# A change to a kernel

A Trainium2 kernel in Tile for eight cores. Each change is traced through the code before it is run; then its result is given, and at the end why.

## The inputs

From the reference program:

~~~python
kernel_name = 'mk_flamingo_gated_d1_seqx_r4_3ae2ac'
~~~

The reference program's inputs, by name, type and shape, before any split over the cores:

~~~text
x: bfloat16 [8, 512, 256]
ctx_1024: bfloat16 [8, 512, 256]
g_xattn: bfloat16 [1]
g_ffn: bfloat16 [1]
L0_xattn_Wq: bfloat16 [256, 256]
L0_xattn_bq: bfloat16 [256]
L0_xattn_Wk: bfloat16 [256, 256]
L0_xattn_bk: bfloat16 [256]
L0_xattn_Wv: bfloat16 [256, 256]
L0_xattn_bv: bfloat16 [256]
L0_xattn_Wo: bfloat16 [256, 256]
L0_xattn_bo: bfloat16 [256]
L0_ffn_clip_x: bfloat16 [1]
L0_ffn_clip_down: bfloat16 [1]
L0_ffn_w_gate: bfloat16 [704, 256]
L0_ffn_w_up: bfloat16 [704, 256]
L0_ffn_w_down: bfloat16 [256, 704]
~~~

## The kernel

This version passes the check below.

~~~python
import contextlib
import ml_dtypes
import numpy as np
import concourse.bass as bass
import concourse.tile as tile
from concourse import mybir
from concourse.libnrt import CoreAddress, get_dma_mask_from_physical, logical_to_physical_core_id
F32 = mybir.dt.float32
BF16 = mybir.dt.bfloat16
F16 = mybir.dt.float16
I8 = mybir.dt.int8
ALU = mybir.AluOpType
ACT = mybir.ActivationFunctionType
AX = mybir.AxisListType
ENG = mybir.EngineType
MAGIC = 12582912.0
C16 = 1536.0
ALL = ("core_a", "core_b", "hbm")
GRP = [list(range(8))]
def input_shard_spec():
    return {"x": (None, ALL, None), "ctx_1024": (None, ALL, None)}
def kernel(tc, ins, outs):
    nc = tc.nc
    out = outs[0]
    x, ctx = ins["x"], ins["ctx_1024"]
    V, S, G, T = nc.vector, nc.scalar, nc.gpsimd, nc.tensor
    cm = np.zeros((128, 132), np.float32)
    p = np.arange(128)
    cm[:, :128] = np.eye(128)
    cm[:, 128] = (p % 32) < 16
    cm[:, 129] = (p % 32) >= 16
    cm[:, 130] = -cm[:, 129]
    cdram = nc.inline_tensor(cm)
    bdram = nc.inline_tensor(np.eye(128).astype(ml_dtypes.bfloat16))
    es = contextlib.ExitStack()
    with es:
        cp = es.enter_context(tc.sbuf_pool(name="const", bufs=1))
        wp = es.enter_context(tc.sbuf_pool(name="work", bufs=1))
        ps = es.enter_context(tc.psum_pool(name="ps", bufs=1))
        psc_ctx = tc.psum_pool(name="psc", bufs=1)
        psc = psc_ctx.__enter__()
        cx = cp.tile([128, 4, 256], BF16, name="cx")
        xt = cp.tile([128, 4, 256], BF16, name="xt")
        identb = cp.tile([128, 128], BF16, name="identb")
        cst = cp.tile([128, 132], F32, name="cst")
        w_sb = {n: cp.tile([128, 2, 256], BF16, name="w" + n) for n in ("Wq", "Wk", "Wv", "Wo")}
        def ld_w(eng, n):
            eng.dma_start(out=w_sb[n][:], in_=ins["L0_xattn_" + n][:, :].rearrange("(c p) n -> p c n", p=128))
        nc.sync.dma_start(out=cx[:], in_=ctx[:, :, :].flatten().rearrange("(t p d) -> p t d", p=128, d=256))
        nc.scalar.dma_start(out=identb[:], in_=bdram[:])
        ld_w(nc.sync, "Wk")
        nc.sync.dma_start(out=xt[:], in_=x[:, :, :].flatten().rearrange("(t p d) -> p t d", p=128, d=256))
        nc.sync.dma_start(out=cst[:], in_=cdram[:])
        ld_w(nc.sync, "Wq")
        ld_w(nc.sync, "Wv")
        wgu = cp.tile([128, 2, 6, 256], BF16, name="wgu")
        wd = cp.tile([128, 2, 704], BF16, name="wd")
        for i, n in enumerate(("L0_ffn_w_gate", "L0_ffn_w_up")):
            nc.sync.dma_start(out=wgu[:, i, 0:5, :], in_=ins[n][0:640, :].rearrange("(c p) d -> p c d", p=128))
            nc.sync.dma_start(out=wgu[0:64, i, 5, :], in_=ins[n][640:704, :])
        nc.sync.dma_start(out=wd[:], in_=ins["L0_ffn_w_down"][:, :].rearrange("(c p) i -> p c i", p=128))
        ld_w(nc.sync, "Wo")
        bq3 = cp.tile([1, 2, 256], BF16, name="bq3")
        nc.scalar.dma_start(out=bq3[:, 1, :], in_=ins["L0_xattn_bk"][:].unsqueeze(0))
        nc.scalar.dma_start(out=bq3[:, 0, :], in_=ins["L0_xattn_bq"][:].unsqueeze(0))
        bo = cp.tile([128, 256], BF16, name="bo")
        bvb = cp.tile([128, 256], BF16, name="bvb")
        sc4 = cp.tile([128, 4], BF16, name="sc4")
        identf = cst[:, :128]
        identh = cp.tile([128, 128], F16, name="identh")
        one1 = cp.tile([1, 128], BF16, name="one1")
        tbf = cp.tile([128, 256], F32, name="tbf")
        tbh = cp.tile([128, 2, 256], F16, name="tbh")
        th512 = cp.tile([128, 1], F32, name="th512")
        ones16 = cp.tile([128, 1], F16, name="ones16")
        negc = cp.tile([128, 1], F32, name="negc")
        mhalf = cp.tile([128, 4], F32, name="mhalf")
        c16 = cp.tile([128, 1], F32, name="c16")
        dummy = cp.tile([128, 1], F32, name="dummy")
        Qbd = wp.tile([128, 4, 8, 4, 64], F16, name="Qbd")
        wkd = cp.tile([128, 2, 16, 2, 16], BF16, name="wkd")
        wqd = cp.tile([128, 2, 16, 2, 16], BF16, name="wqd")
        bqkd = cp.tile([1, 2, 16, 2, 16], BF16, name="bqkd")
        bqkf = cp.tile([128, 2, 4], F32, name="bqkf")
        front = wp.tile([128, 8192], F16, name="front", tag="E3")
        mKA = front[:, 0:1024].rearrange("p (i k q b) -> p i k q b", i=16, k=2, q=4)
        mKB = front[:, 1024:2048].rearrange("p (i k q b) -> p i k q b", i=16, k=2, q=4)
        xnT = front[:, 2048:4096].rearrange("p (a c t) -> p a c t", a=2, c=2)
        mV = front[0:64, 4096:6144].rearrange("p (b d) -> p b d", b=8)
        KA = wp.tile([128, 8, 16, 2, 4, 8], F16, name="KA")
        KB = wp.tile([128, 8, 16, 2, 4, 8], F16, name="KB")
        Vs = wp.tile([128, 4, 8, 256], F16, name="Vs")
        def dup_w(dst, n, eng):
            for d in range(2):
                eng.tensor_copy(out=dst[:, :, :, d, :], in_=w_sb[n][:].rearrange("p c (h d) -> p c h d", d=16))
        with tc.manual_schedule(engines={ENG.PE, ENG.Activation, ENG.DVE, ENG.Pool}):
            wz = cp.tile([128, 512], BF16, name="wz")
            def warm(n, tag="m"):
                pw = (ps if tag == "m" else psc).tile([128, 512], F32, name="pw", tag=tag, bufs=4 if tag == "m" else 2)
                for _ in range(n):
                    T.matmul(pw[:], lhsT=wz[:, 0:128], rhs=wz[:], start=True, stop=True)
            V.memset(wz[:], 0.0)
            G.memset(negc[:], -3.0)
            G.memset(one1[:], 1.0)
            G.memset(ones16[:], 1.0)
            S.activation(out=dummy[:], in_=negc[:], func=ACT.Exp)
            V.memset(Qbd[:, 0:3], 0.0)
            nc.gpsimd.dma_start(out=bvb[:], in_=ins["L0_xattn_bv"][:].partition_broadcast(128))
            for i, n in enumerate(("g_xattn", "g_ffn", "L0_ffn_clip_x", "L0_ffn_clip_down")):
                nc.gpsimd.dma_start(out=sc4[:, i:i + 1], in_=ins[n][:].partition_broadcast(128))
            nc.gpsimd.dma_start(out=bo[:], in_=ins["L0_xattn_bo"][:].partition_broadcast(128))
            G.memset(mhalf[:], -0.5)
            G.memset(Qbd[:, 3], 0.0)
            G.memset(c16[:], C16)
            warm(7)
            cT = wp.tile([128, 2, 512], BF16, name="cT")
            ptc = []
            for dc in range(2):
                pt = ps.tile([128, 512], BF16, name="ptc", tag="m", bufs=4)
                for t in range(4):
                    T.transpose(pt[:, t * 128:(t + 1) * 128], cx[:, t, dc * 128:(dc + 1) * 128], identb[:])
                ptc.append(pt)
            dup_w(wkd, "Wk", V)
            S.copy(out=cT[:, 0], in_=ptc[0][:])
            V.tensor_copy(out=cT[:, 1], in_=ptc[1][:])
            for d in range(2):
                V.tensor_copy(out=bqkd[:, :, :, d, :], in_=bq3[:, 0:2].rearrange("p c (h d) -> p c h d", d=16))
            pb0 = psc.tile([128, 2, 4], F32, name="pb0", tag="sc", bufs=2)
            for i in range(2):
                for qd in range(4):
                    T.matmul(pb0[:, i, qd:qd + 1], lhsT=bqkd[:, i, qd * 4:qd * 4 + 4].rearrange("p a b c -> p (a b c)"), rhs=one1[:, 0:1], start=True, stop=True)
            V.tensor_copy(out=bqkf[:], in_=pb0[:])
            st1 = wp.tile([128, 4, 6], F32, name="st1")
            mv = wp.tile([128, 4, 2], F32, name="mv1")
            ve1 = wp.tile([128, 4], F32, name="ve1")
            rs = wp.tile([128, 4], F32, name="rs1")
            for t in range(4):
                V.bn_stats(out=st1[:, t, :], in_=xt[:, t, :])
            for t in range(4):
                V.bn_aggr(out=mv[:, t, :], in_=st1[:, t, :])
            V.tensor_scalar(out=ve1[:], in0=mv[:, :, 1], scalar1=1e-5, scalar2=None, op0=ALU.add)
            for t in range(4):
                G.tensor_tensor(out=rs[:, t:t + 1], in0=ve1[:, t:t + 1], in1=mhalf[:, t:t + 1], op=ALU.pow)
            bqs = cp.tile([128, 4], F32, name="bqs")
            for qd in range(4):
                pk = ps.tile([128, 8, 2, 2, 16], F32, name="pk", tag="m", bufs=4)
                for dc in range(2):
                    T.matmul(pk[:], lhsT=wkd[:, dc, qd * 4:qd * 4 + 4].rearrange("p a b c -> p (a b c)"), rhs=cT[:, dc, :], start=dc == 0, stop=dc == 1)
                for kp, m_ in enumerate((mKA, mKB)):
                    S.activation(out=m_[:, :, :, qd, :].rearrange("p i k b -> p b k i"), in_=pk[:, :, kp], func=ACT.Identity, bias=bqkf[:, 1, qd:qd + 1])
            V.tensor_scalar(out=bqs[:], in0=bqkf[:, 0, :], scalar1=0.25, scalar2=None, op0=ALU.mult)
            ccm = tc.collective(replica_groups=GRP, shared_outs=[KA[:], KB[:], Vs[:]], sems=3)
            cc = ccm.__enter__()
            flat = "p r i k q b -> p r (i k q b)"
            for K_, m_, sem in ((KA, mKA, cc.sems[0]), (KB, mKB, cc.sems[1])):
                inc = cc.remote_dma_broadcast_einops(K_[:].rearrange(flat), m_.rearrange("p i k q b -> p (i k q b)"), remote_sem=sem, repeat="R p f -> S p R f")
                cc.wait_inc(sem, inc, acquire=[K_[:]])
            xn = wp.tile([128, 4, 256], F32, name="xn")
            for t in range(4):
                V.tensor_scalar(out=xn[:, t, :], in0=xt[:, t, :], scalar1=mv[:, t, 0:1], scalar2=rs[:, t:t + 1],
                                op0=ALU.subtract, op1=ALU.mult)
            dup_w(wqd, "Wq", G)
            warm(3)
            pts = [ps.tile([128, 512], F32, name="pt", tag="m", bufs=4) for dc in range(2)]
            for t in range(4):
                for dc in range(2):
                    T.transpose(pts[dc][:, t * 128:(t + 1) * 128], xn[:, t, dc * 128:(dc + 1) * 128], identf)
            for dc in range(2):
                S.copy(out=xnT[:, 0, dc, :], in_=pts[dc][:])
                V.tensor_tensor(out=xnT[:, 1, dc, :], in0=pts[dc][:], in1=xnT[:, 0, dc, :], op=ALU.subtract)
            warm(2)
            V.tensor_copy(out=identh[:], in_=identf)
            th = cp.tile([128, 4], F32, name="th")
            S.activation(out=th[:, 0:2], in_=sc4[:, 0:2], func=ACT.Tanh)
            S.activation(out=th[:, 2:4], in_=sc4[:, 2:4], func=ACT.Tanh, scale=0.5)
            pqs = []
            for qd in range(4):
                pq = ps.tile([128, 512], F32, name="pq", tag="m", bufs=4)
                n = 0
                for hl in range(2):
                    for dc in range(2):
                        T.matmul(pq[:], lhsT=wqd[:, dc, qd * 4:qd * 4 + 4].rearrange("p a b c -> p (a b c)"), rhs=xnT[:, hl, dc, :], start=n == 0, stop=n == 3)
                        n += 1
                pqs.append(pq)
            def q1(qd):
                qh = front[:, 6144 + 512 * (qd % 2):6656 + 512 * (qd % 2)]
                tq_ = wp.tile([128, 512], F32, name="qt", tag="qf", bufs=2)
                S.activation(out=qh, in_=pqs[qd][:], func=ACT.Identity, scale=0.25, bias=bqs[:, qd:qd + 1])
                G.tensor_scalar(out=tq_[:], in0=qh, scalar1=cst[:, 130:131], scalar2=bqs[:, qd:qd + 1], op0=ALU.mult, op1=ALU.add)
                return tq_
            def q2(qd, tq_):
                qs = front[:, 7168 + 512 * (qd % 2):7680 + 512 * (qd % 2)]
                V.scalar_tensor_tensor(out=qs, in0=pqs[qd][:], scalar=0.25, in1=tq_[:], op0=ALU.mult, op1=ALU.add)
                for hh in range(4):
                    o = Qbd[32 * hh:32 * hh + 32, qd, :, hh, :]
                    i_ = qs[32 * hh:32 * hh + 32, :].rearrange("p (b q) -> p b q", b=8)
                    if hh == 3:
                        S.copy(out=o, in_=i_)
                    else:
                        (G if hh == 2 else V).tensor_copy(out=o, in_=i_)
            t0_ = q1(0)
            t1_ = q1(1)
            q2(0, t0_)
            t0_ = q1(2)
            q2(1, t1_)
            t1_ = q1(3)
            q2(2, t0_)
            q2(3, t1_)
            def vproj(i):
                pv = ps.tile([128, 256], F32, name="pv", tag="m", bufs=4)
                for dc in range(2):
                    T.matmul(pv[:], lhsT=cT[:, dc, i * 128:i * 128 + 128], rhs=w_sb["Wv"][:, dc, :], start=dc == 0, stop=dc == 1)
                for j in range(2):
                    V.tensor_tensor(out=mV[:, 2 * i + j, :], in0=pv[64 * j:64 * j + 64, :], in1=bvb[64 * j:64 * j + 64, :], op=ALU.add)
            def vsend():
                inc = 0
                for kc in range(4):
                    inc += cc.remote_dma_broadcast_einops(Vs[:, kc].rearrange("p b d -> p (b d)"), mV[kc * 16:kc * 16 + 16].rearrange("p b d -> p (b d)"),
                                                          remote_sem=cc.sems[2], repeat="R p f -> S (R p) f")
                cc.wait_inc(cc.sems[2], inc, acquire=[Vs[:]])
                ccm.__exit__(None, None, None)
            V.tensor_scalar(out=th512[:], in0=th[:, 0:1], scalar1=512.0, scalar2=None, op0=ALU.mult)
            sg = cp.tile([128, 2], F32, name="sg")
            V.tensor_scalar(out=sg[:], in0=th[:, 2:4], scalar1=1.0, scalar2=0.5 / 127.0, op0=ALU.add, op1=ALU.mult)
            nsg = cp.tile([128, 1], F32, name="nsg")
            V.tensor_scalar(out=nsg[:], in0=sg[:, 0:1], scalar1=-1.0, scalar2=None, op0=ALU.mult)
            def kview(kc, qd, b):
                return (KA, KB)[kc // 2][:, :, :, kc % 2, qd, b].rearrange("p r i -> p (r i)")
            E = [wp.tile([128, 8, 1024], F16, name=f"E{kc}") for kc in range(4)]
            rr = wp.tile([128, 4, 64], F32, name="rr")
            rb = wp.tile([128, 4, 1, 64], F16, name="rb")
            am = wp.tile([128, 14], F32, name="am")
            ainv = wp.tile([128, 14], F32, name="ainv")
            wo_par = cp.tile([128, 2, 2, 256], BF16, name="wo_par")
            pS = {}
            def scores(s):
                kc, b = divmod(s, 8)
                pe = psc.tile([128, 1024], F32, name="pe", tag="sc", bufs=2)
                for qd in range(4):
                    if s == 0:
                        warm(4 if qd < 2 else 3)
                    T.matmul(pe[:, qd * 256:(qd + 1) * 256], lhsT=kview(kc, qd, b),
                             rhs=Qbd[:, qd, b].rearrange("p a q -> p (a q)"), start=True, stop=True)
                w = 512 if s == 31 else 1024
                for o in range(0, 1024, w):
                    S.activation(out=E[kc][:, b, o:o + w], in_=pe[:, o:o + w], func=ACT.Exp, bias=negc[:])
            def pre(eng, kc, b):
                pp = wp.tile([128, 1024], F16, name="pp", bufs=2)
                eng.tensor_tensor(out=pp[:], in0=E[kc][:, b], in1=E[kc][:, b + 1], op=ALU.add)
                return pp[:]
            def sums(kc, src, first=False, last=False):
                if first:
                    pS[kc] = ps.tile([128, 64], F32, name="pS", tag="m", bufs=4)
                for g in range(16):
                    T.matmul(pS[kc][:], lhsT=identh[:], rhs=src[:, g * 64:(g + 1) * 64], start=first and g == 0, stop=last and g == 15)
            po2 = {}
            def av(kc, b):
                if b // 2 not in po2:
                    po2[b // 2] = ps.tile([128, 2, 2, 2, 64], F32, name="po", tag="m", bufs=4)
                po = po2[b // 2]
                for half in range(2):
                    for j in range(4):
                        hp = half * 4 + j
                        T.matmul(po[32 * j:32 * j + 32, half, :, b % 2, :], lhsT=Vs[:, kc, b, 32 * hp:32 * hp + 32],
                                 rhs=E[kc][:, b, hp * 128:hp * 128 + 128],
                                 start=kc == 0 and b % 2 == 0 and half == 0,
                                 stop=kc == 3 and b % 2 == 1 and half == 1, tile_position=(0, 32 * j))
            def recips(kc):
                V.reciprocal(out=rr[:, kc], in_=pS[kc][:])
                V.tensor_scalar(out=rb[:, kc, 0, :], in0=rr[:, kc], scalar1=th512[:], scalar2=None, op0=ALU.mult)
            def mult(eng, kc, b):
                ev = E[kc][:, b].rearrange("p (g q) -> p g q", q=64)
                eng.tensor_tensor(out=ev, in0=ev, in1=rb[:, kc].to_broadcast([128, 16, 64]), op=ALU.mult)
            okh = wp.tile([128, 4, 64], F16, name="okh")
            cnt = wp.tile([128, 2], F16, name="cnt")
            okn = wp.tile([1, 1], mybir.dt.int32, name="okn")
            def guard(k0, k1):
                V.tensor_scalar(out=okh[:, k0:k1], in0=rr[:, k0:k1], scalar1=1.0 / 6.0e4, scalar2=None, op0=ALU.is_ge)
                V.scalar_tensor_tensor(out=okh[:, k0:k1], in0=rr[:, k0:k1], scalar=50.0, in1=okh[:, k0:k1], op0=ALU.is_le, op1=ALU.mult,
                                       accum_out=cnt[:, k0 // 3:k0 // 3 + 1])
            def wquant(i, c):
                if i < 2:
                    tq = wp.tile([128, 256], F16, name="tq", bufs=2)
                    src, sc = wgu[:, i, c, :], ainv[:, i * 6 + c:i * 6 + c + 1]
                else:
                    tq = wp.tile([128, 704], F16, name="tq2")
                    src, sc = wd[:, c, :], ainv[:, 12 + c:13 + c]
                G.tensor_scalar(out=tq[:], in0=src, scalar1=sc, scalar2=C16, op0=ALU.mult, op1=ALU.add)
                G.tensor_scalar(out=src, in0=tq[:], scalar1=1.0, scalar2=-C16, op0=ALU.mult, op1=ALU.add)
            def bias_prep():
                G.tensor_scalar(out=tbf[:], in0=bo[:], scalar1=th[:, 0:1], scalar2=0.0, op0=ALU.mult, op1=ALU.add)
                G.tensor_copy(out=tbh[:, 0, :], in_=tbf[:])
                G.tensor_tensor(out=tbh[:, 1, :], in0=tbf[:], in1=tbh[:, 0, :], op=ALU.subtract)
            wjobs = [(i, c) for i in range(2) for c in range(6)] + [(2, 0), (2, 1)]
            pend = {}
            EARLY = {18: (0, 0), 20: (0, 2), 23: (1, 0), 26: (1, 2), 28: (2, 0), 31: (2, 2)}
            G.memset(wgu[64:128, :, 5, :], 0.0)
            for s in range(32):
                kc, b = divmod(s, 8)
                scores(s)
                if s < 4:
                    vproj(s)
                if b in (5, 6):
                    sums(kc, pend[kc, 2 * b - 10], first=b == 5)
                elif kc and b == 0:
                    sums(kc - 1, pend[kc - 1, 4])
                elif kc and b == 1:
                    sums(kc - 1, pend[kc - 1, 6], last=True)
                if s in (0, 5, 12):
                    i0, i1, w_ = {0: (0, 6, wgu[:, 0]), 5: (6, 12, wgu[:, 1]), 12: (12, 14, wd[:])}[s]
                    V.tensor_reduce(out=am[:, i0:i1], in_=w_, axis=AX.X, op=ALU.max, apply_absolute_value=True)
                    V.tensor_scalar(out=am[:, i0:i1], in0=am[:, i0:i1], scalar1=1e-30, scalar2=1.0 / 127.0, op0=ALU.max, op1=ALU.mult)
                    V.reciprocal(out=ainv[:, i0:i1], in_=am[:, i0:i1])
                elif s == 7:
                    for par in range(2):
                        V.tensor_scalar(out=wo_par[:, par], in0=w_sb["Wo"][:], scalar1=cst[:, 128 + par:129 + par], scalar2=None, op0=ALU.mult)
                if kc and b == 0:
                    pend[kc - 1, 6] = pre(V, kc - 1, 6)
                if b == 4:
                    pend[kc, 2] = pre(V, kc, 2)
                if b == 6:
                    pend[kc, 4] = pre(V, kc, 4)
                if kc and b == 2:
                    recips(kc - 1)
                if 10 <= s < 18:
                    mult(V, 0, s - 10)
                elif 18 <= s < 24:
                    mult(V, 1, s - 18)
                elif 26 <= s < 32:
                    mult(V, 2, s - 26)
                if s == 29:
                    guard(0, 3)
                if s in EARLY:
                    kc_, b_ = EARLY[s]
                    av(kc_, b_)
                    av(kc_, b_ + 1)
                if s == 0:
                    bias_prep()
                if s == 4:
                    vsend()
                if b == 2:
                    pend[kc, 0] = pre(G, kc, 0)
                elif s in (19, 21):
                    mult(G, 1, 6 + (s == 21))
                elif s in (27, 29):
                    mult(G, 2, 6 + (s == 29))
                elif wjobs and s >= 3:
                    wquant(*wjobs.pop(0))
            assert not wjobs, wjobs
            wguT = wp.tile([128, 2, 2, 640], BF16, name="wguT")
            wmix = wp.tile([128, 2, 2, 64], BF16, name="wmix")
            wdT = wp.tile([128, 6, 256], BF16, name="wdT")
            def wguT_make(i):
                for dc in range(2):
                    pt = ps1.tile([128, 1024], BF16, name="ptw", tag="s1", bufs=4)
                    for c in range(6):
                        T.transpose(pt[:, c * 128:(c + 1) * 128], wgu[:, i, c, dc * 128:(dc + 1) * 128], identb[:])
                    (V.tensor_copy if dc else S.copy)(out=wguT[:, i, dc], in_=pt[:, 0:640])
                    (V.tensor_copy if dc else S.copy)(out=wmix[:, dc, i], in_=pt[:, 640:704])
            def wdT_make(ic):
                n = 128 if ic < 5 else 64
                pt = ps.tile([128, 256], BF16, name="ptd", tag="m", bufs=4)
                for c in range(2):
                    T.transpose(pt[:n, c * 128:(c + 1) * 128], wd[:, c, ic * 128:ic * 128 + n], identb[:])
                S.copy(out=wdT[:n, ic, :], in_=pt[:n, :])
            sums(3, pend[3, 4])
            sums(3, E[3][:, 6])
            sums(3, E[3][:, 7], last=True)
            recips(3)
            guard(3, 4)
            mult(V, 3, 0)
            mult(G, 3, 2)
            rest = [(kc, b) for b in range(4, 8) for kc in range(3)]
            for a_ in rest:
                av(*a_)
            pf = psc.tile([1, 1], F32, name="pf", tag="sc", bufs=2)
            for i in range(2):
                T.matmul(pf[:], lhsT=cnt[:, i:i + 1], rhs=ones16[:], start=i == 0, stop=i == 1)
            S.copy(out=okn[:], in_=pf[:])
            mult(V, 3, 1)
            NB = 3
            warm(3, "sc")
            OT = wp.tile([128, 2, 4, 2, 2, 128], F16, name="OT")
            xc = wp.tile([128, 4, 256], F32, name="xc")
            x1 = xc
            xn2 = wp.tile([128, 4, 256], F32, name="xn2", tag="xn")
            mxr = wp.tile([128, 4], F32, name="mxr")
            mx4 = wp.tile([128, 4], F32, name="mx4")
            st2 = wp.tile([128, 4, 6], F32, name="st2")
            mv2 = wp.tile([128, 4, 2], F32, name="mv2")
            ve2 = wp.tile([128, 4], F32, name="ve2")
            rs2 = wp.tile([128, 4], F32, name="rs2")
            py = {}
            px2 = {}
            def exact_softmax():
                mx5 = wp.tile([128, 5, 64], F32, name="mx5", tag="cT")
                mxp = mx5[:, 4]
                sd = xn2
                def rescore(kc, b):
                    pe = psc.tile([128, 1024], F32, name="pe", tag="sc", bufs=2)
                    for qd in range(4):
                        T.matmul(pe[:, qd * 256:(qd + 1) * 256],
                                 lhsT=(KA, KB)[kc // 2][:, :, :, kc % 2, qd, bass.ds(b, 1)].rearrange("p r i o -> p (r i o)"),
                                 rhs=Qbd[:, qd, bass.ds(b, 1)].rearrange("p o a q -> p (o a q)"), start=True, stop=True)
                    return pe
                V.memset(mx5[:], -3.0e38)
                with tc.For_i(0, 16, hint_engines=()) as i_:
                        b = i_ % 8
                        for kc in range(4):
                            pe = rescore(kc, b)
                            V.tensor_reduce(out=mxp, in_=pe[:].rearrange("p (g q) -> p q g", q=64), axis=AX.X, op=ALU.max)
                            V.tensor_tensor(out=mx5[:, kc], in0=mx5[:, kc], in1=mxp, op=ALU.max)
                            V.tensor_tensor(out=sd[:].rearrange("p t (g q) -> p (t g) q", q=64), in0=pe[:].rearrange("p (g q) -> p g q", q=64),
                                            in1=mx5[:, kc].unsqueeze(1).to_broadcast([128, 16, 64]), op=ALU.subtract)
                            S.activation(out=E[kc][:, bass.ds(b, 1)].rearrange("p o f -> p (o f)"), in_=sd[:].rearrange("p t d -> p (t d)"), func=ACT.Exp)
                for kc in range(4):
                    V.tensor_reduce(out=mxp, in_=E[kc][:].rearrange("p b (g q) -> p q b g", q=64), axis=AX.XY, op=ALU.add)
                    V.reciprocal(out=rr[:, kc], in_=mxp)
                    V.tensor_scalar(out=rb[:, kc, 0, :], in0=rr[:, kc], scalar1=th512[:], scalar2=None, op0=ALU.mult)
                    nb = 8 if kc < 3 else NB
                    e_ = E[kc][:, 0:nb].rearrange("p b (g q) -> p (b g) q", q=64)
                    V.tensor_tensor(out=e_, in0=e_, in1=rb[:, kc].to_broadcast([128, nb * 16, 64]), op=ALU.mult)
                osb = KA[:].rearrange("p r i k q b -> p (r i k q b)").bitcast(F32)[:, 0:2048].rearrange("p (b h r q) -> p b h r q", b=8, h=2, r=2)
                with tc.For_i(0, 8, hint_engines=()) as b:
                    pd = psc.tile([128, 2, 512], F32, name="pe", tag="sc", bufs=2)
                    for half in range(2):
                        for kc in range(3):
                            T.matmul(pd[:, half, :], lhsT=Vs[:, kc, bass.ds(b, 1), half * 128:half * 128 + 128].rearrange("p o d -> p (o d)"),
                                     rhs=E[kc][:, bass.ds(b, 1), half * 512:half * 512 + 512].rearrange("p o f -> p (o f)"), start=kc == 0, stop=kc == 2)
                        for j in range(4):
                            V.tensor_copy(out=osb[32 * j:32 * j + 32, bass.ds(b, 1), half].rearrange("p o r q -> p (o r q)"), in_=pd[32 * j:32 * j + 32, half, j * 128:j * 128 + 128])
                for bp in range(4):
                    for half in range(2):
                        V.tensor_copy(out=po2[bp][:, half].rearrange("p r b q -> p b r q"), in_=osb[:, 2 * bp:2 * bp + 2, half])
            flag = nc.values_load(okn[:])
            with tc.If(flag < 128 * 256):
                exact_softmax()
            psc_ctx.__exit__(None, None, None)
            ps1 = es.enter_context(tc.psum_pool(name="ps1", bufs=1, reuse_waits="tile"))
            def pin(bp):
                return po2[bp][:].rearrange("p h r b q -> p (h r b q)")
            def ohl(hl, bp):
                return OT[:, hl, bp].rearrange("p h r q -> p (h r q)")
            def o_hi(bp):
                S.activation(out=ohl(0, bp), in_=pin(bp), func=ACT.Copy, scale=1.0 / 512)
            def o_lo(bp):
                V.scalar_tensor_tensor(out=ohl(1, bp), in0=pin(bp), scalar=1.0 / 512, in1=ohl(0, bp), op0=ALU.mult, op1=ALU.subtract)
            def wo_pre(bp):
                py[bp] = ps1.tile([128, 256], F32, name="py", tag="s1", bufs=4)[:]
                T.matmul(py[bp], lhsT=identb[:], rhs=xt[:, bp, :], start=True, stop=False)
                for hl in range(2):
                    T.matmul(py[bp], lhsT=identh[:], rhs=tbh[:, hl, :], start=False, stop=False)
            def wo(bp):
                for hl in range(2):
                    for half in range(2):
                        for par in range(2):
                            T.matmul(py[bp], lhsT=OT[:, hl, bp, half, par, :], rhs=wo_par[:, par, half, :],
                                     start=False, stop=hl + half + par == 3)
            def ln2a(t):
                V.bn_stats(out=st2[:, t, :], in_=py[t])
                V.bn_aggr(out=mv2[:, t, :], in_=st2[:, t, :])
                V.tensor_scalar(out=ve2[:, t:t + 1], in0=mv2[:, t, 1:2], scalar1=1e-5, scalar2=None, op0=ALU.add)
                G.tensor_tensor(out=rs2[:, t:t + 1], in0=ve2[:, t:t + 1], in1=mhalf[:, t:t + 1], op=ALU.pow)
                S.activation(out=xc[:, t, :], in_=py[t], func=ACT.Identity, scale=-1.0, bias=mv2[:, t, 0:1])
            def ln2b(t):
                V.tensor_reduce(out=mxr[:, t:t + 1], in_=xc[:, t, :], axis=AX.X, op=ALU.max, apply_absolute_value=True)
            def ln2c(t):
                G.tensor_scalar(out=xn2[:, t, :], in0=xc[:, t, :], scalar1=rs2[:, t:t + 1], scalar2=0.0, op0=ALU.mult, op1=ALU.add)
                for dc in range(2):
                    if t == 0:
                        px2[dc] = ps.tile([128, 512], F32, name="px2", tag="m", bufs=4)
                    T.transpose(px2[dc][:, t * 128:(t + 1) * 128], xn2[:, t, dc * 128:(dc + 1) * 128], identf)
            for b in range(NB, 7):
                mult(V, 3, b)
            mult(G, 3, 7)
            wo_pre(0)
            wo_pre(1)
            for bp in range(4):
                av(3, 2 * bp)
                av(3, 2 * bp + 1)
                o_hi(bp)
                o_lo(bp)
            wo_pre(2)
            wo(0)
            wo_pre(3)
            wo(1)
            ln2a(0)
            wo(2)
            ln2a(1)
            ln2b(0)
            wo(3)
            ln2a(2)
            ln2b(1)
            ln2c(0)
            ln2c(1)
            ln2a(3)
            ln2b(2)
            ln2b(3)
            V.tensor_tensor(out=mx4[:], in0=mxr[:], in1=rs2[:], op=ALU.mult)
            wguT_make(0)
            def allmax(part, n, nm):
                g8 = wp.tile([128, 8, n], F32, name="g8" + nm)
                with tc.collective(replica_groups=GRP, shared_outs=[g8[:]], sems=1) as cc:
                    (recv,) = cc.sems
                    inc = cc.remote_dma_broadcast_einops(g8[:], part, remote_sem=recv, repeat="R p f -> S p R f")
                    if nm == "x":
                        during_x()
                    cc.wait_inc(recv, inc, acquire=[g8[:]])
                m1 = wp.tile([128, 1], F32, name="m1" + nm)
                V.tensor_reduce(out=m1[:], in_=g8[:].rearrange("p r f -> p (r f)"), axis=AX.X, op=ALU.max)
                pm = ps.tile([128, 128], F32, name="pm" + nm, tag="m", bufs=4)
                T.matmul(pm[:], lhsT=m1[:].to_broadcast([128, 128]), rhs=identf, start=True, stop=True)
                m2 = wp.tile([128, 1], F32, name="m2" + nm)
                V.tensor_reduce(out=m2[:], in_=pm[:], axis=AX.X, op=ALU.max)
                return m2
            def during_x():
                ln2c(2)
                ln2c(3)
                wguT_make(1)
                S.activation(out=dummy[:], in_=negc[:], func=ACT.Silu)
                warm(2)
            gx = allmax(mx4[:], 4, "x")
            for t in range(4):
                G.tensor_scalar(out=xc[:, t, :], in0=xc[:, t, :], scalar1=-1.0, scalar2=mv2[:, t, 0:1], op0=ALU.mult, op1=ALU.add)
            eva = wp.tile([128, 4, 8, 256], BF16, name="eva", tag="KA")
            ev = [eva[:, t] for t in range(4)]
            G.memset(eva[:].rearrange("p t r d -> p (t r d)").bitcast(F32), 0.0)
            sx = wp.tile([128, 1], F32, name="sx")
            V.tensor_scalar(out=sx[:], in0=gx[:], scalar1=1e-30, scalar2=nsg[:], op0=ALU.max, op1=ALU.mult)
            isx = wp.tile([128, 1], F32, name="isx")
            V.reciprocal(out=isx[:], in_=sx[:])
            xq = [wp.tile([128, 512], F16, name=f"xq{dc}") for dc in range(2)]
            xq8 = wp.tile([128, 2, 512], I8, name="xq8", tag="E0")
            warm(4)
            V.tensor_scalar(out=xq8[:, 0], in0=px2[0][:], scalar1=isx[:], scalar2=None, op0=ALU.mult)
            S.activation(out=xq8[:, 1], in_=px2[1][:], func=ACT.Copy, scale=isx[:])
            for dc in range(2):
                V.tensor_copy(out=xq[dc][:], in_=xq8[:, dc])
            sgu = wp.tile([128, 12], F32, name="sgu")
            V.tensor_scalar(out=sgu[:], in0=am[:, 0:12], scalar1=sx[:], scalar2=-1.0, op0=ALU.mult, op1=ALU.mult)
            h = wp.tile([128, 6, 512], F32, name="h", tag="E1")
            hm = wp.tile([128, 6], F32, name="hm")
            G.memset(hm[:], 0.0)
            G.memset(h[64:128, 5, :], 0.0)
            swdB = wp.tile([128, 256], F32, name="swdB")
            for ic in range(6):
                pl, tg = (ps1, "s1") if ic % 2 == 0 else (ps, "m")
                pg = [pl.tile([128, 512], F32, name="pg", tag=tg, bufs=4)[:] for _ in range(2 if ic < 5 else 1)]
                for i in range(len(pg)):
                    for dc in range(2):
                        w_ = wguT[:, i, dc, ic * 128:ic * 128 + 128] if ic < 5 else wmix[:, dc].rearrange("p i c -> p (i c)")
                        T.matmul(pg[i], lhsT=w_, rhs=xq[dc][:], start=dc == 0, stop=dc == 1)
                n = 128 if ic < 5 else 64
                up = pg[1] if ic < 5 else pg[0][64:128]
                sl = wp.tile([128, 512], F32, name="sl", tag="qf", bufs=2)
                S.activation(out=sl[:n], in_=pg[0][:n, :], func=ACT.Silu, scale=sgu[:n, ic:ic + 1])
                if ic in (0, 2):
                    us = wp.tile([128, 512], F32, name="us", tag="pp", bufs=2)
                    S.activation(out=us[:], in_=up, func=ACT.Copy, scale=sgu[:, 6 + ic:7 + ic])
                    G.tensor_tensor(out=h[:, ic, :], in0=us[:], in1=sl[:], op=ALU.mult)
                else:
                    V.scalar_tensor_tensor(out=h[:n, ic, :], in0=up, scalar=sgu[:n, 6 + ic:7 + ic], in1=sl[:n],
                                           op0=ALU.mult, op1=ALU.mult)
                for k in {1: (1, 0), 3: (3, 2), 4: (4,), 5: (5,)}.get(ic, ()):
                    m = 128 if k < 5 else 64
                    V.tensor_reduce(out=hm[:m, k:k + 1], in_=h[:m, k, :], axis=AX.X, op=ALU.max, apply_absolute_value=True)
            pb = ps.tile([128, 256], F32, name="pb", tag="m", bufs=4)
            for c in range(2):
                T.matmul(pb[:, c * 128:(c + 1) * 128], lhsT=am[:, 12 + c:13 + c].to_broadcast([128, 128]), rhs=identf, start=True, stop=True)
            V.tensor_scalar(out=swdB[:], in0=pb[:], scalar1=th[:, 1:2], scalar2=None, op0=ALU.mult)
            for ic in range(6):
                wdT_make(ic)
            gh = allmax(hm[:], 6, "h")
            warm(5)
            sh = wp.tile([128, 1], F32, name="sh")
            V.tensor_scalar(out=sh[:], in0=gh[:], scalar1=1e-30, scalar2=sg[:, 1:2], op0=ALU.max, op1=ALU.mult)
            ish = wp.tile([128, 1], F32, name="ish")
            V.reciprocal(out=ish[:], in_=sh[:])
            mine = [wp.tile([128, 256], BF16, name=f"mine{t}", tag=("tq2", "cT", "xq0", "xq1")[t]) for t in range(4)]
            hqa = wp.tile([128, 4, 6, 128], F16, name="hqa", tag="E2")
            hq8 = wp.tile([128, 4, 6, 128], I8, name="hq8", tag="E3")
            def hq1(t):
                hv = h[:, :, t * 128:(t + 1) * 128]
                if t in (0, 2):
                    V.tensor_scalar(out=hq8[:, t], in0=hv, scalar1=ish[:], scalar2=None, op0=ALU.mult)
                else:
                    S.activation(out=hq8[:, t], in_=hv, func=ACT.Copy, scale=ish[:])
            def hq2(t):
                V.tensor_copy(out=hqa[:, t], in_=hq8[:, t])
                pd = ps.tile([128, 256], F32, name="pd", tag="m", bufs=4)
                for ic in range(6):
                    n = 128 if ic < 5 else 64
                    T.matmul(pd[:], lhsT=hqa[:n, t, ic, :], rhs=wdT[:n, ic, :], start=ic == 0, stop=ic == 5)
                return pd
            def fin(t, pd):
                td = wp.tile([128, 256], F32, name="td", bufs=2)
                V.scalar_tensor_tensor(out=td[:], in0=pd[:], scalar=sh[:], in1=swdB[:], op0=ALU.mult, op1=ALU.mult)
                V.tensor_tensor(out=mine[t][:], in0=td[:], in1=x1[:, t, :], op=ALU.add)
            pds = {}
            hq1(1)
            hq1(3)
            hq1(0)
            pds[0] = hq2(0)
            hq1(2)
            pds[1] = hq2(1)
            pds[2] = hq2(2)
            fin(0, pds[0])
            pds[3] = hq2(3)
            fin(1, pds[1])
            fin(2, pds[2])
            fin(3, pds[3])
        with tc.collective(replica_groups=GRP, shared_outs=[eva[:]], sems=4) as cc:
            for arm in tc.SwitchCoreId([ENG.Pool], n=128):
                rank = arm.logical % 8
                phys = [logical_to_physical_core_id(arm.logical - rank + r, arm.node_id_4) for r in range(8)]
                root = CoreAddress.from_physical(phys[0])
                if True:
                    mask = get_dma_mask_from_physical(int(arm) % 128, phys[0])
                    for t in range(4):
                        cc.remote_dma(ev[t][:, rank, :], mine[t][:], remote_sem=cc.sems[t], pid=root.pnc, routing_id=root.rid, dma_engine_mask=mask)
                if not rank:
                    cc.wait_entry_barrier(synchronizes=[eva[:]])
                    inc = sum(bin(get_dma_mask_from_physical(phys[r], phys[0])).count("1") for r in range(8))
                    for t in range(4):
                        cc.wait_inc(cc.sems[t], inc, acquire=[ev[t]])
        ov = out[:, :, :].rearrange("(t c) (r q) d -> c t q r d", c=2, r=8)
        for t in range(4):
            for c in range(2):
                eng = nc.sync if c else nc.scalar
                eng.dma_start(out=ov[c, t], in_=ev[t][64 * c:64 * c + 64, :, :])
~~~

## The check

Each version is built for the chip and then run in the instruction-level simulator with its race detector on. The run must end, and the outputs must be finite and agree with the reference within bounds. A version can fail by a data race, a semaphore race, a deadlock, NaN or inf, wrong values, a read of memory that it has not written, or a refusal by the build. The simulator fills memory that was never written with NaN and refuses most reads of bytes that still belong to an earlier tile. Tile gives a tile its slot at its first write; tiles of one tag take their slots in the order in which the code first writes them, while other ready work may be reordered; a deadlock over slots is found when the kernel is built.

## Change 1, to the kernel above

~~~diff
--- before.py
+++ after.py
@@ -222,8 +222,10 @@
             V.tensor_scalar(out=th512[:], in0=th[:, 0:1], scalar1=512.0, scalar2=None, op0=ALU.mult)
             sg = cp.tile([128, 2], F32, name="sg")
             V.tensor_scalar(out=sg[:], in0=th[:, 2:4], scalar1=1.0, scalar2=0.5 / 127.0, op0=ALU.add, op1=ALU.mult)
-            nsg = cp.tile([128, 1], F32, name="nsg")
-            V.tensor_scalar(out=nsg[:], in0=sg[:, 0:1], scalar1=-1.0, scalar2=None, op0=ALU.mult)
+            idx_ = cp.tile([128, 128], F32, name="idx_")
+            idh_ = cp.tile([128, 128], F32, name="idh_")
+            V.tensor_scalar(out=idx_[:], in0=identf, scalar1=sg[:, 0:1], scalar2=-1.0, op0=ALU.mult, op1=ALU.mult)
+            V.tensor_scalar(out=idh_[:], in0=identf, scalar1=sg[:, 1:2], scalar2=None, op0=ALU.mult)
             def kview(kc, qd, b):
                 return (KA, KB)[kc // 2][:, :, :, kc % 2, qd, b].rearrange("p r i -> p (r i)")
             E = [wp.tile([128, 8, 1024], F16, name=f"E{kc}") for kc in range(4)]
@@ -496,7 +498,7 @@
             ln2a(3)
             ln2b(2)
             ln2b(3)
-            V.tensor_tensor(out=mx4[:], in0=mxr[:], in1=rs2[:], op=ALU.mult)
+            V.scalar_tensor_tensor(out=mx4[:], in0=mxr[:], scalar=1e-30, in1=rs2[:], op0=ALU.max, op1=ALU.mult)
             wguT_make(0)
             def allmax(part, n, nm):
                 g8 = wp.tile([128, 8, n], F32, name="g8" + nm)
@@ -509,9 +511,9 @@
                 m1 = wp.tile([128, 1], F32, name="m1" + nm)
                 V.tensor_reduce(out=m1[:], in_=g8[:].rearrange("p r f -> p (r f)"), axis=AX.X, op=ALU.max)
                 pm = ps.tile([128, 128], F32, name="pm" + nm, tag="m", bufs=4)
-                T.matmul(pm[:], lhsT=m1[:].to_broadcast([128, 128]), rhs=identf, start=True, stop=True)
+                T.matmul(pm[:], lhsT=m1[:].to_broadcast([128, 128]), rhs=(idx_ if nm == "x" else idh_)[:], start=True, stop=True)
                 m2 = wp.tile([128, 1], F32, name="m2" + nm)
-                V.tensor_reduce(out=m2[:], in_=pm[:], axis=AX.X, op=ALU.max)
+                V.tensor_reduce(out=m2[:], in_=pm[:], axis=AX.X, op=ALU.min if nm == "x" else ALU.max)
                 return m2
             def during_x():
                 ln2c(2)
@@ -519,14 +521,12 @@
                 wguT_make(1)
                 S.activation(out=dummy[:], in_=negc[:], func=ACT.Silu)
                 warm(2)
-            gx = allmax(mx4[:], 4, "x")
+            sx = allmax(mx4[:], 4, "x")
             for t in range(4):
                 G.tensor_scalar(out=xc[:, t, :], in0=xc[:, t, :], scalar1=-1.0, scalar2=mv2[:, t, 0:1], op0=ALU.mult, op1=ALU.add)
             eva = wp.tile([128, 4, 8, 256], BF16, name="eva", tag="KA")
             ev = [eva[:, t] for t in range(4)]
             G.memset(eva[:].rearrange("p t r d -> p (t r d)").bitcast(F32), 0.0)
-            sx = wp.tile([128, 1], F32, name="sx")
-            V.tensor_scalar(out=sx[:], in0=gx[:], scalar1=1e-30, scalar2=nsg[:], op0=ALU.max, op1=ALU.mult)
             isx = wp.tile([128, 1], F32, name="isx")
             V.reciprocal(out=isx[:], in_=sx[:])
             xq = [wp.tile([128, 512], F16, name=f"xq{dc}") for dc in range(2)]
@@ -540,7 +540,7 @@
             V.tensor_scalar(out=sgu[:], in0=am[:, 0:12], scalar1=sx[:], scalar2=-1.0, op0=ALU.mult, op1=ALU.mult)
             h = wp.tile([128, 6, 512], F32, name="h", tag="E1")
             hm = wp.tile([128, 6], F32, name="hm")
-            G.memset(hm[:], 0.0)
+            G.memset(hm[:], 1e-30)
             G.memset(h[64:128, 5, :], 0.0)
             swdB = wp.tile([128, 256], F32, name="swdB")
             for ic in range(6):
@@ -570,43 +570,48 @@
             V.tensor_scalar(out=swdB[:], in0=pb[:], scalar1=th[:, 1:2], scalar2=None, op0=ALU.mult)
             for ic in range(6):
                 wdT_make(ic)
-            gh = allmax(hm[:], 6, "h")
-            warm(5)
-            sh = wp.tile([128, 1], F32, name="sh")
-            V.tensor_scalar(out=sh[:], in0=gh[:], scalar1=1e-30, scalar2=sg[:, 1:2], op0=ALU.max, op1=ALU.mult)
+            warm(8)
+            sh = allmax(hm[:], 6, "h")
+            warm(3)
             ish = wp.tile([128, 1], F32, name="ish")
             V.reciprocal(out=ish[:], in_=sh[:])
             mine = [wp.tile([128, 256], BF16, name=f"mine{t}", tag=("tq2", "cT", "xq0", "xq1")[t]) for t in range(4)]
             hqa = wp.tile([128, 4, 6, 128], F16, name="hqa", tag="E2")
             hq8 = wp.tile([128, 4, 6, 128], I8, name="hq8", tag="E3")
-            def hq1(t):
-                hv = h[:, :, t * 128:(t + 1) * 128]
-                if t in (0, 2):
-                    V.tensor_scalar(out=hq8[:, t], in0=hv, scalar1=ish[:], scalar2=None, op0=ALU.mult)
+            def q8(eng, t, i0=0, i1=6):
+                hv = h[:, i0:i1, t * 128:(t + 1) * 128]
+                if eng is S:
+                    S.activation(out=hq8[:, t, i0:i1], in_=hv, func=ACT.Copy, scale=ish[:])
                 else:
-                    S.activation(out=hq8[:, t], in_=hv, func=ACT.Copy, scale=ish[:])
-            def hq2(t):
-                V.tensor_copy(out=hqa[:, t], in_=hq8[:, t])
-                pd = ps.tile([128, 256], F32, name="pd", tag="m", bufs=4)
+                    eng.tensor_scalar(out=hq8[:, t, i0:i1], in0=hv, scalar1=ish[:], scalar2=None, op0=ALU.mult)
+            def c8(eng, t, i0=0, i1=6):
+                (S.copy if eng is S else eng.tensor_copy)(out=hqa[:, t, i0:i1], in_=hq8[:, t, i0:i1])
+            def ffn2(t):
+                pds[t] = pd = ps.tile([128, 256], F32, name="pd", tag="m", bufs=4)
                 for ic in range(6):
                     n = 128 if ic < 5 else 64
                     T.matmul(pd[:], lhsT=hqa[:n, t, ic, :], rhs=wdT[:n, ic, :], start=ic == 0, stop=ic == 5)
-                return pd
             def fin(t, pd):
                 td = wp.tile([128, 256], F32, name="td", bufs=2)
                 V.scalar_tensor_tensor(out=td[:], in0=pd[:], scalar=sh[:], in1=swdB[:], op0=ALU.mult, op1=ALU.mult)
                 V.tensor_tensor(out=mine[t][:], in0=td[:], in1=x1[:, t, :], op=ALU.add)
             pds = {}
-            hq1(1)
-            hq1(3)
-            hq1(0)
-            pds[0] = hq2(0)
-            hq1(2)
-            pds[1] = hq2(1)
-            pds[2] = hq2(2)
+            q8(V, 0, 0, 3)
+            q8(S, 0, 3, 6)
+            c8(V, 0, 0, 3)
+            c8(V, 0, 3, 6)
+            ffn2(0)
+            q8(S, 1)
+            q8(S, 3)
+            q8(V, 2)
+            c8(G, 1)
+            ffn2(1)
             fin(0, pds[0])
-            pds[3] = hq2(3)
+            c8(V, 2)
+            c8(S, 3)
+            ffn2(2)
             fin(1, pds[1])
+            ffn2(3)
             fin(2, pds[2])
             fin(3, pds[3])
         with tc.collective(replica_groups=GRP, shared_outs=[eva[:]], sems=4) as cc:
@@ -614,17 +619,19 @@
                 rank = arm.logical % 8
                 phys = [logical_to_physical_core_id(arm.logical - rank + r, arm.node_id_4) for r in range(8)]
                 root = CoreAddress.from_physical(phys[0])
-                if True:
+                if rank:
                     mask = get_dma_mask_from_physical(int(arm) % 128, phys[0])
                     for t in range(4):
                         cc.remote_dma(ev[t][:, rank, :], mine[t][:], remote_sem=cc.sems[t], pid=root.pnc, routing_id=root.rid, dma_engine_mask=mask)
                 if not rank:
                     cc.wait_entry_barrier(synchronizes=[eva[:]])
-                    inc = sum(bin(get_dma_mask_from_physical(phys[r], phys[0])).count("1") for r in range(8))
+                    inc = sum(bin(get_dma_mask_from_physical(phys[r], phys[0])).count("1") for r in range(1, 8))
                     for t in range(4):
                         cc.wait_inc(cc.sems[t], inc, acquire=[ev[t]])
+        for t in range(4):
+            nc.sync.dma_start(out=out[2 * t:2 * t + 2, 0:64, :], in_=mine[t][:].rearrange("(c q) d -> c q d", c=2))
         ov = out[:, :, :].rearrange("(t c) (r q) d -> c t q r d", c=2, r=8)
         for t in range(4):
             for c in range(2):
                 eng = nc.sync if c else nc.scalar
-                eng.dma_start(out=ov[c, t], in_=ev[t][64 * c:64 * c + 64, :, :])
+                eng.dma_start(out=ov[c, t][:, 1:8, :], in_=ev[t][64 * c:64 * c + 64, 1:8, :])
~~~

### Trace

1. The diff, in order.
- `nsg` goes; `idx_` and `idh_`, both [128,128] F32, join `cp`.
- `mx4` becomes one `scalar_tensor_tensor` with a floor of 1e-30.
- In `allmax` the matmul's `rhs` becomes `idx_` or `idh_`, and the "x" reduce becomes a min.
- `gx` and the old `sx` tile give way to `sx = allmax(...)`.
- `hm` is filled with 1e-30.
- `gh` and the old `sh` go; `warm(8)` and `warm(3)` replace `warm(5)`.
- `hq1`/`hq2` become `q8`/`c8`/`ffn2`, over `hq8` (tag E3), `hqa` (E2) and `pd` (PSUM tag "m", 4 buffers).
- Rank 0 no longer sends to itself; `inc` sums ranks 1 to 7.
- Four new DMAs write `out[2*t:2*t+2, 0:64, :]` from `mine[t]`; the `ev` stores shrink to r = 1:8.

2. Who writes the new matrices? `idx_ = identf * sg[:,0:1] * -1.0` and `idh_ = identf * sg[:,1:2]` run on VectorE, after the `sg` instruction. `identf` is a view of `cst`, which `nc.sync` loads. A [P,1] scalar and an immediate is also the form of `sgu`. Both tiles are fully written before `allmax`, and no line still names `nsg`, `gx` or `gh`. Legal and defined.

3. Space, in bytes per partition, rounding to 32. `cp` before the change: inputs and weights through `sc4` about 20,032; `identh` to `dummy` about 2,752; `wkd`, `wqd`, `bqkd` 6,144; `wz`, `wo_par` and small tiles about 3,232. That is about 32,160. `wp`: `Qbd` 16,384; E0 to E3 65,536; KA, KB, Vs 49,152; `cT` 2,048; `xn` 4,096; `qf` 4,096; `pp` 4,096; `wguT`, `wmix`, `wdT` 8,704; `OT` 8,192; `xc` 4,096; `td` 2,048; `xq` 2,048; the rest about 6,800. That is about 177,300. The growth is 1,024 - 32 for `nsg` - 64 for `sx` and `sh`, so about 210,400. About 2,500 bytes remain.

4. Does the scale keep its value and sign? In `pm`, entry (i,j) = sum over k of m1[k] * idx_[k,j] = -sg0 * m1[j], since `sg` is equal on all partitions. The min over j is -sg0 * max(m1), what the old `gx * nsg` gave. `xc` is stored as mean minus y, so a negative `isx` still restores the sign, and `sgu` still multiplies by -1.0. For "h", `idh_` with max gives sg1 * max, the old `sh`. The scaling now takes place in the fp32 matmul; the rounding shift is tiny.

5. Can a scale be zero and give inf? For x, `mx4 = max(mxr, 1e-30) * rs2`, and `rs2` is positive. For h, the six `tensor_reduce` lines overwrite columns 0 to 4 on all rows and column 5 on rows 0:64. Rows 64:128 of column 5 keep 1e-30, so the global max is at least 1e-30. The reciprocals stay finite.

6. The two `warm` calls: each opens one `pw` tile of tag "m" with no reader. Before `warm(8)` the slots hold `pb` and `ptd` tiles, whose readers are the VectorE `swdB` and the ScalarE copies. Those readers wait on nothing later on TensorE. Then come `pmh`, `pw` and four `pd`. `pmh` is read by the VectorE reduce ahead of every `fin`. With four slots, `pd[3]` can need at most the slots of `pw` or `pm`, both already freed.

7. The tail, engine by engine.
- VectorE: `q8` 0 (0:3), `c8` 0 (0:3), `c8` 0 (3:6), `q8` 2, fin 0, `c8` 2, fin 1, fin 2, fin 3.
- ScalarE: `q8` 0 (3:6), `q8` 1, `q8` 3, `c8` 3.
- GpSimd: `c8` 1.
- TensorE: ffn2 0, 1, 2, 3.

Does any wait point forward? `c8(V,0,3,6)` waits for the first ScalarE item. ffn2(1) waits for GpSimd, which waits for ScalarE's second. fin(1) waits for ffn2(1), and ffn2(2) waits for `c8(V,2)`, which precedes fin(1). ffn2(3) waits for `c8(S,3)`. There is no cycle.

8. Are all of `hq8` and `hqa` written before being read? t=0: both halves of each. t=1: `q8(S,1)`, `c8(G,1)`. t=2: VectorE twice. t=3: ScalarE twice. Each covers ic 0:6. Rows 64:128 of `h[:,5]` come from the memset. GpSimd's new copy is SBUF to SBUF, so no PSUM operand reaches it. `pds = {}` runs before the first `ffn2` call. Each `pd` is a separate live tile, so a VectorE read of `pd[0]` does not share a bank with ffn2(1).

9. The semaphores. Ranks 1 to 7 each issue four `remote_dma`, one per `cc.sems[t]`, with a mask from their core to the root. Rank 0 waits on the sum of bits for r in `range(1, 8)`. Removed sender and removed term match. Rank 0 still calls `wait_entry_barrier(synchronizes=[eva[:]])` and has no other send that needs one. Each t has its own semaphore and one threshold.

10. Does the output stay covered? Before, slot r=0 of rank 0 came through `ev[t][:,0,:]`. Now `mine[t]` row p = 64c + q goes to batch 2t + c, sequence q. The input load puts flat row 128t + p in partition p, and each core holds 64 sequence rows, so this is batch 2t + p//64, row p%64. For t=0: partitions 0-63 to batch 0, 64-127 to batch 1; for t=3: batches 6 and 7. The `ev` stores cover rows 64:512. The regions are disjoint, and all of `mine` is written by `fin`. Other ranks put their own rows where zeros stood; the lines that read the result are left out, but the old zeros on those ranks could not have been a full answer.

11. The SBUF side of that DMA: `mine[t][:].rearrange("(c q) d -> c q d", c=2)` has dims of 64 partitions x 2, then 1 partition x 64, then 256 elements. The Trainium skill's DMA page warns that a non-leading dim stepping whole partitions builds and runs but mis-addresses, since the partition comes from dim 0 only. Read that way, the second dim would run 64 * 512 bytes along one partition, outside `mine`. Unlike its example `(k p) f -> p k f`, this split keeps partition order: 64 x 2 and 1 x 64 fold back into one dim of 128 partitions. Whether the builder folds it, or the simulator indexes it flat, is not in the printed lines. The danger stays open; nothing printed shows that it fires.

12. Weighing. The scale, floors, schedule, slots, space and semaphore counts all close. The riskiest new access is the split-partition read of `mine[t]`; its 128 rows, in order, are those that `fin` writes with `out=mine[t][:]`, which closes it for flat addressing only. Under the stricter addressing it would be a read outside the tile. The forecast is a pass, with that one doubt.

Verdict before the run: it passes the check (chance of passing: 66 in 100).

### Result

The version read memory that it had not written, or went out of bounds.

~~~text
concourse.bass_interp.WorkerFailure: Worker process crashed during simulation: 1 (exit code 1), 2 (exit code 1), 3 (exit code 1), 4 (exit code 1), 5 (exit code 1), 6 (exit code 1), 7 (exit code 1), 8 (exit code 1)
Worker 1 raised ValueError: mine0_1672: access pattern [[16384, 2], [1, 16384]] at element offset 0, with 2-byte elements, spans bytes [0, 32768) of each partition, counted from the tensor's first byte there, but the tensor's bytes there are [0, 512). On trn2 a run past the end does not wrap into the next partition: it lands on whatever is allocated after the tensor in the same one. Keep the access inside the tensor, or allocate one tensor that covers the whole range
(The other workers' errors are in this exception's `raised`, and on stderr.)
~~~

## Trying a fix

Step 11 found this fault. `mine[t][:].rearrange("(c q) d -> c q d", c=2)` leads with 2 partitions 64 rows apart, 64 * 256 = 16384 elements, and then runs 16384 elements, 32768 bytes, inside each partition of `mine0`, whose bytes there end at 512. All four stores share the slip, so the split of partitions must leave the SBUF side.

~~~diff
--- before.py
+++ after.py
@@ -630,5 +630,6 @@
                         cc.wait_inc(cc.sems[t], inc, acquire=[ev[t]])
         for t in range(4):
-            nc.sync.dma_start(out=out[2 * t:2 * t + 2, 0:64, :], in_=mine[t][:].rearrange("(c q) d -> c q d", c=2))
+            for c in range(2):
+                nc.sync.dma_start(out=out[2 * t + c, 0:64, :], in_=mine[t][64 * c:64 * c + 64, :])
         ov = out[:, :, :].rearrange("(t c) (r q) d -> c t q r d", c=2, r=8)
         for t in range(4):
~~~

Each store now reads 64 partitions of 256 elements and writes a [64, 256] block of batch 2t + c, the same rows as before, disjoint from the `ev` stores over rows 64:512. The store count rises from four to eight; no tile or semaphore total of the collective changes. The run stopped before this read ended, so a fault in the sends to rank 0, the barrier or the values could still be hidden; steps 8 and 9 found none. Chance of passing: 85 in 100.

The patched version passed the check.

The run shows that the eight stores stay inside `mine[t]` and that the check finds no fault in the sends, the wait for `inc` or the output values; the patched version was not run on a chip. The patch cures the fault. It gives up one store per `t` over all 128 partitions for two of 64, and keeps the rest of the change.

## Why change 1 failed

The deciding rule stands in the message and on the Trainium skill's DMA and SBUF pages: only dim 0 of an SBUF access pattern selects partitions, and every later dim steps inside the same partition, without a wrap.

Before the change no store read `mine[t]` through a split view: rank 0's rows went out by `cc.remote_dma` from the plain `mine[t][:]`, and the final stores sliced `ev[t]` with `64 * c:64 * c + 64`.

A chip would be harmed too: by the DMA page the store would read from partitions 0 and 64 whatever lies after the tensor and write it to the output (not run).

The trace in hindsight. Step 11 found the place and the right rule, then left it open, and step 12 closed it "for flat addressing only" and forecast a pass. Step 10 was false where it stated, without that condition, that row p = 64c + q of `mine[t]` goes to batch 2t + c, sequence q: through the split view, only row 0 of each half is read from its own partition. The doubt rested on a fold of 64 x 2 and 1 x 64 into one dim of 128 partitions. The message shows the opposite fold: `q` and `d` merged into one run, and `c` stayed as dim 0. The DMA page's warning on `(k p) f -> p k f` rests on dim 0, not on row order, so keeping the order was no defence. The `ev` stores, which the change only narrows to r = 1:8, already slice partitions directly, and the patched version gives the stores of `mine[t]` the same form.

Step 3's totals are rounded estimates; the message does not concern space.

To carry over. When a change gives a DMA or a compute instruction an SBUF view whose partition axis has been split by `rearrange`, check whether a dim after dim 0 steps whole partitions, and compare the bytes that those later dims span with the tensor's bytes in one partition; partition order does not rescue the view.
